# A change to a kernel

A Trainium2 kernel in Tile for eight cores. Each change is traced through the code before it is run; then its result is given, and at the end why.

## The inputs

From the reference program:

~~~python
kernel_name = 'mk_macaron_d2_jaxref_r8_f5cf4f'
~~~

The reference program's inputs, by name, type and shape, before any split over the cores:

~~~text
L0_attn_x: bfloat16 [16, 256, 128]
L0_attn_Wqa: bfloat16 [128, 64]
L0_attn_Wqb: bfloat16 [64, 128]
L0_attn_Wkva: bfloat16 [128, 32]
L0_attn_Wkvb: bfloat16 [32, 64]
L0_attn_Wout: bfloat16 [128, 128]
L0_attn_bout: bfloat16 [128]
L0_ffn_w_gate: bfloat16 [352, 128]
L0_ffn_w_up: bfloat16 [352, 128]
L0_ffn_w_down: bfloat16 [128, 352]
L1_attn_Wqkv: bfloat16 [128, 384]
L1_attn_bqkv: bfloat16 [384]
L1_attn_Wout: bfloat16 [128, 128]
L1_attn_bout: bfloat16 [128]
L1_ffn_router_w: bfloat16 [8, 128]
L1_ffn_w_gate: bfloat16 [8, 128, 512]
L1_ffn_w_up: bfloat16 [8, 128, 512]
L1_ffn_w_down: bfloat16 [8, 512, 128]
~~~

## The kernel

This version passes the check below.

~~~python
import numpy as np
from concourse import mybir
import concourse.bass as bass
F32 = mybir.dt.float32
F32R = mybir.dt.float32r
F16 = mybir.dt.float16
BF16 = mybir.dt.bfloat16
I16 = mybir.dt.int16
OP = mybir.AluOpType
ACT = mybir.ActivationFunctionType
AX = mybir.AxisListType
def input_shard_spec():
    return {"L0_attn_x": (("core_a", "core_b", "hbm"), None, None)}
def _host_consts():
    d = 8
    inv_freq = (1.0 / 10000.0 ** (np.arange(0, d, 2, dtype=np.float32) / d)).astype(np.float32)
    t = np.arange(256, dtype=np.float32)
    fr = np.outer(t, inv_freq).astype(np.float32)
    cos, sin = np.cos(fr), np.sin(fr)
    tab = np.zeros((128, 2, 16), np.float32)
    for tt in range(2):
        c, s = cos[tt * 128:(tt + 1) * 128], sin[tt * 128:(tt + 1) * 128]
        tab[:, tt, 0:8:2] = c
        tab[:, tt, 1:8:2] = c
        tab[:, tt, 8:16:2] = -s
        tab[:, tt, 9:16:2] = s
    return tab.reshape(128, 32)
def kernel(tc, ins, outs):
    nc = tc.nc
    import ml_dtypes
    V, S, G, T = nc.vector, nc.scalar, nc.gpsimd, nc.tensor
    ident_d = nc.inline_tensor(np.eye(128, dtype=np.float32).astype(ml_dtypes.bfloat16), name="ident_c")
    identf_d = nc.inline_tensor(np.eye(128, dtype=np.float32), name="identf_c")
    identh_d = nc.inline_tensor(np.eye(128, dtype=np.float16), name="identh_c")
    rope_d = nc.inline_tensor(_host_consts(), name="rope_c")
    sel = np.zeros((8, 8, 128), np.float32)
    for e in range(8):
        sel[e, e, :] = 1.0
    sel_d = nc.inline_tensor(sel.reshape(8, 1024).astype(ml_dtypes.bfloat16), name="sel_c")
    kk, qq = np.meshgrid(np.arange(128), np.arange(128), indexing="xy")
    NEG = -30000.0
    msk = np.zeros((128, 2, 128), np.float32)
    msk[:, 0, :] = np.where(kk > qq, NEG, 0.0)
    msk[:, 1, :] = np.where(kk < qq, NEG, 0.0)
    msk_d = nc.inline_tensor(msk.reshape(128, 256), name="mask_c")
    import contextlib
    st = contextlib.ExitStack()
    with st:
        cp = st.enter_context(tc.sbuf_pool(name="const", bufs=1))
        wk = st.enter_context(tc.sbuf_pool(name="work", bufs=1))
        ps = st.enter_context(tc.psum_pool(name="psum", bufs=2))
        def sb(shape, dt, name):
            return cp.tile(shape, dt, name=name)
        x_bf = sb([128, 4, 128], BF16, "x_bf")
        nc.sync.dma_start(out=x_bf[:], in_=ins["L0_attn_x"].rearrange("b (t p) e -> p (b t) e", p=128))
        wgu_n = sb([88, 8, 128], BF16, "wgu_n")
        nc.scalar.dma_start(out=wgu_n[:, 0:4, :], in_=ins["L0_ffn_w_gate"].rearrange("(c p) h -> p c h", p=88))
        nc.scalar.dma_start(out=wgu_n[:, 4:8, :], in_=ins["L0_ffn_w_up"].rearrange("(c p) h -> p c h", p=88))
        wd_n = sb([128, 352], BF16, "wd_n")
        nc.sync.dma_start(out=wd_n[:], in_=ins["L0_ffn_w_down"][:, :])
        ident = sb([128, 128], BF16, "ident")
        nc.sync.dma_start(out=ident[:], in_=ident_d[:, :])
        identh = sb([128, 128], F16, "identh")
        nc.sync.dma_start(out=identh[:], in_=identh_d[:, :])
        identf = sb([128, 128], F32, "identf")
        nc.sync.dma_start(out=identf[:], in_=identf_d[:, :])
        rope = sb([128, 2, 16], F32, "rope")
        nc.sync.dma_start(out=rope[:], in_=rope_d[:, :].rearrange("p (t c) -> p t c", t=2))
        wqa = sb([128, 64], BF16, "wqa")
        nc.sync.dma_start(out=wqa[:], in_=ins["L0_attn_Wqa"][:, :])
        wqb = sb([64, 128], BF16, "wqb")
        nc.sync.dma_start(out=wqb[:], in_=ins["L0_attn_Wqb"][:, :])
        wkva = sb([128, 32], BF16, "wkva")
        nc.sync.dma_start(out=wkva[:], in_=ins["L0_attn_Wkva"][:, :])
        wkvb = sb([32, 64], BF16, "wkvb")
        nc.sync.dma_start(out=wkvb[:], in_=ins["L0_attn_Wkvb"][:, :])
        wo0 = sb([128, 128], BF16, "wo0")
        nc.sync.dma_start(out=wo0[:], in_=ins["L0_attn_Wout"][:, :])
        bo0 = sb([1, 128], BF16, "bo0")
        nc.sync.dma_start(out=bo0[:], in_=ins["L0_attn_bout"][None, :])
        wqkv1 = sb([128, 384], BF16, "wqkv1")
        nc.sync.dma_start(out=wqkv1[:], in_=ins["L1_attn_Wqkv"][:, :])
        bq1 = sb([1, 384], BF16, "bq1")
        nc.sync.dma_start(out=bq1[:], in_=ins["L1_attn_bqkv"][None, :])
        wo1 = sb([128, 128], BF16, "wo1")
        nc.sync.dma_start(out=wo1[:], in_=ins["L1_attn_Wout"][:, :])
        bo1 = sb([1, 128], BF16, "bo1")
        nc.sync.dma_start(out=bo1[:], in_=ins["L1_attn_bout"][None, :])
        rw = sb([8, 128], BF16, "rw")
        nc.sync.dma_start(out=rw[:], in_=ins["L1_ffn_router_w"][:, :])
        selt = sb([128, 8, 128], BF16, "selt")
        G.memset(selt[:], 0.0)
        nc.sync.dma_start(out=selt[0:8], in_=sel_d[:, :].rearrange("k (e m) -> k e m", e=8))
        maskt = sb([128, 2, 128], F32, "maskt")
        nc.sync.dma_start(out=maskt[:], in_=msk_d[:, :].rearrange("p (t c) -> p t c", t=2))
        mwg = sb([128, 8, 512], BF16, "mwg")
        mwu = sb([128, 8, 512], BF16, "mwu")
        mwd = sb([128, 8, 4, 128], BF16, "mwd")
        for h in range(2):
            es = slice(4 * h, 4 * h + 4)
            nc.sync.dma_start(out=mwg[:, es, :], in_=ins["L1_ffn_w_gate"][es].rearrange("e k f -> k e f"))
            nc.sync.dma_start(out=mwu[:, es, :], in_=ins["L1_ffn_w_up"][es].rearrange("e k f -> k e f"))
            nc.sync.dma_start(out=mwd[:, es], in_=ins["L1_ffn_w_down"][es].rearrange("e (c p) d -> p e c d", p=128))
        ones = sb([128, 512], BF16, "ones")
        V.memset(ones[:], 1.0)
        nhalf = sb([128, 4], F32, "nhalf")
        V.memset(nhalf[:], -0.5)
        zrow = sb([128, 256], BF16, "zrow")
        V.memset(zrow[:], 0.0)
        def bc(ap, n):
            return ap.unsqueeze(len(ap.shape)).to_broadcast(list(ap.shape) + [n])
        def quant(src, dst, P, nb, tag, floor=1e-12, bufs=1):
            amax = wk.tile([128, nb], F32, name="q_amax", tag=tag + "a", bufs=bufs)[:P]
            V.tensor_reduce(out=amax, in_=src, axis=AX.X, op=OP.max, apply_absolute_value=True)
            V.tensor_scalar(out=amax, in0=amax, scalar1=1.0 / 6.0, scalar2=floor, op0=OP.mult, op1=OP.max)
            inv = wk.tile([128, nb], F32, name="q_inv", tag=tag + "i", bufs=bufs)[:P]
            V.tensor_scalar(out=inv, in0=amax, scalar1=1.0 + 2.0 ** -16, scalar2=None, op0=OP.mult)
            V.reciprocal(out=inv, in_=inv)
            xn = wk.tile([128, nb, 16], F32, name="q_xn", tag={"wq1": "P0", "wq2": "P1"}.get(tag, tag + "x"), bufs=bufs)[:P]
            V.tensor_tensor(out=xn, in0=src, in1=bc(inv, 16), op=OP.mult)
            m = wk.tile([128, nb, 16], BF16, name="q_m", tag="slt" if tag[0] == "w" else tag + "m", bufs=2 if tag[0] == "w" else 1)[:P]
            V.tensor_scalar(out=m.bitcast(I16), in0=xn.bitcast(I16)[:, :, 1::2], scalar1=0x7F80, scalar2=None, op0=OP.bitwise_and)
            V.tensor_scalar(out=m, in0=m, scalar1=1.0, scalar2=96.0, op0=OP.max, op1=OP.mult)
            t = wk.tile([128, nb, 16], BF16, name="q_t", tag="sl2" if tag[0] == "w" else tag + "t", bufs=2 if tag[0] == "w" else 1)[:P]
            V.tensor_tensor(out=t, in0=xn, in1=m, op=OP.add)
            V.tensor_tensor(out=t, in0=t, in1=m, op=OP.subtract)
            V.tensor_tensor(out=dst, in0=t, in1=bc(amax, 16), op=OP.mult)
        wgu_q = wk.tile([128, 8, 128], F32, name="wgu_q", tag="QK10")[:88]
        quant(wgu_n[:].rearrange("p c (b k) -> p (c b) k", k=16), wgu_q.rearrange("p c (b k) -> p (c b) k", k=16), 88, 64, "wq1", bufs=1)
        wd_q = sb([128, 352], BF16, "wd_q")
        quant(wd_n[:].rearrange("p (b k) -> p b k", k=16), wd_q[:].rearrange("p (b k) -> p b k", k=16), 128, 22, "wq2", bufs=1)
        wguT = sb([128, 2, 352], F32R, "wguT")
        for c in range(8):
            pt = ps.tile([128, 88], F32, name="pt", tag="big", bufs=3)
            T.transpose(pt[:], wgu_q[:, c, :], identf[:88, :88])
            S.copy(out=wguT[:, c // 4, (c % 4) * 88:(c % 4) * 88 + 88], in_=pt[:])
        wdT = sb([128, 3, 128], BF16, "wdT")
        CH = [(0, 128), (128, 128), (256, 96)]
        for c, (o, n) in enumerate(CH):
            pt = ps.tile([128, 128], BF16, name="pt", tag="big", bufs=3)
            T.transpose(pt[:n, :], wd_q[:, o:o + n], ident[:])
            S.copy(out=wdT[:n, c, :], in_=pt[:n, :])
        w0 = sb([128, 192], F32R, "w0")
        pt = ps.tile([128, 128], BF16, name="pt", tag="big", bufs=3)
        T.transpose(pt[:64, :], wqa[:], ident[:])
        wqaT = sb([64, 128], BF16, "wqaT")
        S.copy(out=wqaT[:], in_=pt[:64, :])
        pt = ps.tile([128, 128], BF16, name="pt", tag="big", bufs=3)
        T.transpose(pt[:32, :], wkva[:], ident[:])
        wkvaT = sb([32, 128], BF16, "wkvaT")
        S.copy(out=wkvaT[:], in_=pt[:32, :])
        pw = ps.tile([128, 512], F32, name="pw", tag="acc")
        T.matmul(pw[:, 0:128], wqaT[:], wqb[:], start=True, stop=True)
        S.copy(out=w0[:, 0:128], in_=pw[:, 0:128])
        pw = ps.tile([128, 512], F32, name="pw", tag="acc")
        T.matmul(pw[:, 0:64], wkvaT[:], wkvb[:], start=True, stop=True)
        S.copy(out=w0[:, 128:192].rearrange("p (c f) -> p f c", c=2), in_=pw[:, 0:64].rearrange("p (f c) -> p f c", c=2))
        wqk1 = sb([128, 2, 4, 4, 32], BF16, "wqk1")
        G.memset(wqk1[:], 0.0)
        bqk1 = sb([128, 2, 4, 4, 32], BF16, "bqk1")
        G.memset(bqk1[:], 0.0)
        for c in range(2):
            G.tensor_copy(out=wqk1[:, c, :, :, 0:8], in_=wqkv1[:, c * 128:(c + 1) * 128].rearrange("p (i j d) -> p i j d", i=4, j=4))
            G.tensor_copy(out=bqk1[0:1, c, :, :, 0:8], in_=bq1[:, c * 128:(c + 1) * 128].rearrange("p (i j d) -> p i j d", i=4, j=4))
        pbv = ps.tile([128, 512], F32, name="pbv", tag="acc")
        T.matmul(pbv[:, 0:128], bq1[:, 256:384], ones[0:1, 0:128], start=True, stop=True)
        bvb = sb([128, 128], BF16, "bvb")
        V.tensor_copy(out=bvb[:], in_=pbv[:, 0:128])
        bout = sb([128, 2, 128], F32, "bout")
        pbo = ps.tile([128, 512], F32, name="pbo", tag="acc")
        T.matmul(pbo[:, 0:128], ones[0:1, 0:128], bo0[:], start=True, stop=True)
        V.tensor_copy(out=bout[:, 0, :], in_=pbo[:, 0:128])
        pbo = ps.tile([128, 512], F32, name="pbo", tag="acc")
        T.matmul(pbo[:, 0:128], ones[0:1, 0:128], bo1[:], start=True, stop=False)
        T.matmul(pbo[:, 0:128], bvb[:], wo1[:], start=False, stop=True)
        V.tensor_copy(out=bout[:, 1, :], in_=pbo[:, 0:128])
        pt = ps.tile([128, 128], BF16, name="pt", tag="big", bufs=3)
        T.transpose(pt[:, 0:8], rw[:], ident[:8, :8])
        rwT = sb([128, 8], BF16, "rwT")
        S.copy(out=rwT[:], in_=pt[:, 0:8])
        qpad = [sb([128, 2, 5, 4, 32], F16, f"qpad{b}") for b in range(2)]
        vaug0 = [sb([128, 2, 4, 9], F16, f"vaug0{b}") for b in range(2)]
        vaug1 = [sb([128, 2, 16, 9], F16, f"vaug1{b}") for b in range(2)]
        for b in range(2):
            G.memset(qpad[b][:], 0.0)
            G.memset(vaug0[b][:], 1.0)
            G.memset(vaug1[b][:], 1.0)
        cwTs = [sb([128, 256], BF16, f"cwT{b}") for b in range(2)]
        for b in range(2):
            G.memset(cwTs[b][:], 0.0)
        lall = sb([128, 4, 32], F32, "lall")
        log = {}
        def note(key, ins):
            log.setdefault(key, []).append(ins)
        def after(x, y):
            tc.add_manual_dep(x.ins, y.ins.name, mybir.DependencyInfo(mybir.DependencyClass.NoSync, mybir.DependencyReason.DATA), reason="table order")
        def wt(shape, dt, name, b, bufs=1):
            return wk.tile(shape, dt, name=name, tag=f"{name}{b}", bufs=bufs)
        def big(shape, dt, name):
            return ps.tile(shape, dt, name=name, tag="big", bufs=3)
        def acc(shape, dt, name):
            return ps.tile(shape, dt, name=name, tag="acc", bufs=2)
        def lnorm(xin, b, dt):
            stt = wt([128, 2, 6], F32, "ln_st", b)
            mv = wt([128, 2, 2], F32, "ln_mv", b)
            for i in range(2):
                V.bn_stats(out=stt[:, i, :], in_=xin[:, i, :])
            for i in range(2):
                V.bn_aggr(out=mv[:, i, :], in_=stt[:, i, :])
            rs = wt([128, 2], F32, "ln_rs", b)
            V.tensor_scalar(out=rs[:], in0=mv[:, :, 1], scalar1=1e-5, scalar2=None, op0=OP.add)
            G.tensor_tensor(out=rs[:], in0=rs[:], in1=nhalf[:, 0:2], op=OP.pow)
            xn = wt([128, 2, 128], dt, "ln_xn" + ("f" if dt == F32 else "b"), b)
            for i in range(2):
                V.tensor_scalar(out=xn[:, i, :], in0=xin[:, i, :], scalar1=mv[:, i, 0:1], scalar2=rs[:, i:i + 1], op0=OP.subtract, op1=OP.mult)
            return xn
        def transp(src, b, f32):
            pt = big([128, 256], F32 if f32 else BF16, "ptx")
            for i in range(2):
                T.transpose(pt[:, i * 128:(i + 1) * 128], src[:, i, :], identf[:] if f32 else ident[:])
            o = wt([128, 256], F32R if f32 else BF16, "xT" + ("f" if f32 else "b"), b)
            S.copy(out=o[:], in_=pt[:])
            return o
        def ffn(b, xin, xout):
            xn = lnorm(xin, b, F32)
            yield
            xq = wt([128, 2, 128], F32, "xq", b)
            quant(xn[:].rearrange("p n (b k) -> p (n b) k", k=16), xq[:].rearrange("p n (b k) -> p (n b) k", k=16), 128, 16, f"qx{b}")
            yield
            xqT = transp(xq, b, True)
            h = wt([128, 2, 352], F32, "ffn_h", b)
            for i in range(2):
                gu = big([128, 2, 512], F32, "gu")
                for c in range(2):
                    T.matmul(gu[:, c, 0:352], xqT[:, i * 128:(i + 1) * 128], wguT[:, c, :], start=True, stop=True)
                th = wt([128, 352], F32, "ffn_t", b, 2)
                S.activation(out=th[:], in_=gu[:, 0, 0:352], func=ACT.Tanh, scale=0.5)
                V.scalar_tensor_tensor(out=h[:, i, :], in0=th[:], scalar=1.0, in1=gu[:, 0, 0:352], op0=OP.add, op1=OP.mult)
                V.tensor_tensor(out=h[:, i, :], in0=h[:, i, :], in1=gu[:, 1, 0:352], op=OP.mult)
                yield
            hq = wt([128, 2, 352], BF16, "ffn_hq", b)
            hqT = wt([128, 2, 3, 128], BF16, "ffn_hqT", b)
            for i in range(2):
                quant(h[:, i].rearrange("p (b k) -> p b k", k=16), hq[:, i].rearrange("p (b k) -> p b k", k=16), 128, 22, f"qh{b}{i}", floor=2e-12)
                pt = big([128, 512], BF16, "pth")
                for c, (o, n) in enumerate(CH):
                    T.transpose(pt[:n, c * 128:(c + 1) * 128], hq[:, i, o:o + n], ident[:])
                S.copy(out=hqT[:, i, 0:2, :], in_=pt[:, 0:256].rearrange("p (c t) -> p c t", c=2))
                S.copy(out=hqT[:96, i, 2, :], in_=pt[:96, 256:384])
                y = acc([128, 128], F32, "ffn_y")
                for c, (o, n) in enumerate(CH):
                    T.matmul(y[:], hqT[:n, i, c, :], wdT[:n, c, :], start=(c == 0), stop=(c == 2))
                V.scalar_tensor_tensor(out=xout[:, i, :], in0=y[:], scalar=0.25, in1=xin[:, i, :], op0=OP.mult, op1=OP.add)
                yield
        def row_max(scores_for):
            mT = wk.tile([128, 4, 256], BF16, name="mT", tag="mT")
            for qb in range(2):
                mpad = wk.tile([128, 4, 4, 32], BF16, name="mpad", tag="mpad")
                V.memset(mpad[:], 0.0)
                mx = wk.tile([128, 4, 4], F32, name="mx", tag="mx")
                for i in range(4):
                    for j in range(4):
                        srow = wk.tile([128, 256], F32, name="srow", tag="srow", bufs=2)
                        nk = scores_for(qb, i, j, srow)
                        V.reduce_max(out=mx[:, i, j:j + 1], in_=srow[:, 0:nk], axis=AX.X)
                V.tensor_scalar(out=mpad[:, :, :, 0], in0=mx[:], scalar1=-1.0, scalar2=None, op0=OP.mult)
                pt = big([128, 512], BF16, "ptm")
                for i in range(4):
                    T.transpose(pt[:, i * 128:(i + 1) * 128], mpad[:, i].rearrange("p j d -> p (j d)"), ident[:])
                S.copy(out=mT[:, :, qb * 128:(qb + 1) * 128], in_=pt[:].rearrange("p (i q) -> p i q", i=4))
            return mT
        def out_proj(av, xb, xout, wo, b, slot):
            l = lall[:, slot, :]
            V.tensor_copy(out=l.rearrange("p (t h) -> p t h", t=2), in_=av[:, :, :, 8])
            r = wt([128, 32], F32, "rl", b)
            V.reciprocal(out=r[:], in_=l)
            O = wt([128, 2, 128], F16, "O", b)
            V.tensor_tensor(out=O[:].rearrange("p t (h d) -> p t h d", d=8), in0=av[:, :, :, 0:8], in1=bc(r[:].rearrange("p (t h) -> p t h", t=2), 8), op=OP.mult)
            pt = big([128, 256], F16, "pto")
            for t in range(2):
                T.transpose(pt[:, t * 128:(t + 1) * 128], O[:, t, :], identh[:])
            OT = wt([128, 256], F16, "OT", b)
            S.copy(out=OT[:], in_=pt[:])
            y = acc([128, 2, 128], F32, "yo")
            for t in range(2):
                T.matmul(y[:, t, :], OT[:, t * 128:(t + 1) * 128], wo[:], start=True, stop=True)
            V.tensor_tensor(out=xout, in0=y[:], in1=xb[:], op=OP.add)
        def attn0(b, xin, xout, safe):
            xn = lnorm(xin, b, F32)
            yield
            xnT = transp(xn, b, True)
            xb = wt([128, 2, 128], F32, "xb", b)
            G.tensor_tensor(out=xb[:], in0=xin, in1=bout[:, 0:1, :].to_broadcast([128, 2, 128]), op=OP.add)
            pq = acc([128, 2, 256], F32, "pq")
            for t in range(2):
                T.matmul(pq[:, t, 0:192], xnT[:, t * 128:(t + 1) * 128], w0[:], start=True, stop=True)
            yield
            r1 = wt([128, 2, 20, 8], F32, "rope1", b)
            r2 = wt([128, 2, 20, 8], F32, "rope2", b)
            qk = pq[:, :, 0:160].rearrange("p t (h d) -> p t h d", d=8)
            V.tensor_tensor(out=r1[:], in0=qk, in1=rope[:, :, 0:8].unsqueeze(2).to_broadcast([128, 2, 20, 8]), op=OP.mult)
            V.tensor_tensor(out=r2[:, :, :, 0:8:2], in0=qk[:, :, :, 1:8:2], in1=rope[:, :, 8:16:2].unsqueeze(2).to_broadcast([128, 2, 20, 4]), op=OP.mult)
            V.tensor_tensor(out=r2[:, :, :, 1:8:2], in0=qk[:, :, :, 0:8:2], in1=rope[:, :, 9:16:2].unsqueeze(2).to_broadcast([128, 2, 20, 4]), op=OP.mult)
            S.copy(out=vaug0[b][:, :, :, 0:8], in_=pq[:, :, 160:192].rearrange("p t (j d) -> p t j d", d=8))
            V.tensor_tensor(out=qpad[b][:, :, 4, :, 0:8], in0=r1[:, :, 16:20, :], in1=r2[:, :, 16:20, :], op=OP.add)
            QT = wt([128, 5, 256], F16, "QT0", b)
            for t in range(2):
                V.tensor_tensor(out=qpad[b][:, t, 0:4, :, 0:8].rearrange("p i j d -> p j i d"),
                                in0=r1[:, t, 0:16, :].rearrange("p (j i) d -> p j i d", j=4),
                                in1=r2[:, t, 0:16, :].rearrange("p (j i) d -> p j i d", j=4), op=OP.add)
                pt = big([128, 640], F16, "ptq")
                for i in range(5):
                    T.transpose(pt[:, i * 128:(i + 1) * 128], qpad[b][:, t, i].rearrange("p j d -> p (j d)"), identh[:])
                S.copy(out=QT[:, :, t * 128:(t + 1) * 128], in_=pt[:].rearrange("p (i q) -> p i q", i=5))
                yield
            sc = 8 ** -0.5
            mT = None
            if safe:
                def scores_for(qb, i, j, srow):
                    pS = big([128, 512], F32, "pS")
                    nk = 128 * (qb + 1)
                    T.matmul(pS[:, 0:nk], QT[32 * j:32 * j + 8, i, qb * 128:(qb + 1) * 128], QT[32 * j:32 * j + 8, 4, 0:nk], start=True, stop=True)
                    if qb:
                        V.tensor_copy(out=srow[:, 0:128], in_=pS[:, 0:128])
                    V.tensor_tensor(out=srow[:, qb * 128:qb * 128 + 128], in0=pS[:, qb * 128:qb * 128 + 128], in1=maskt[:, 0, :], op=OP.add)
                    return nk
                mT = row_max(scores_for)
            Pall = wt([128, 4, 4, 4, 128], BF16, "P", b)
            blocks = ((0, 0), (0, 1), (1, 1))
            for bi, (kb, qb) in enumerate(blocks):
                P = Pall[:, bi]
                for jj in range(2):
                    pS = big([128, 2, 512], F32, "sc0")
                    for j2 in range(2):
                        j = jj * 2 + j2
                        note(("a0p", b, safe), T.matmul(pS[:, j2, :], QT[32 * j:32 * j + 8, 4, kb * 128:(kb + 1) * 128], QT[32 * j:32 * j + 8, 0:4, qb * 128:(qb + 1) * 128], start=True, stop=not safe))
                        if safe:
                            T.matmul(pS[:, j2, :], ones[32 * j:32 * j + 1, 0:128], mT[32 * j:32 * j + 1, :, qb * 128:(qb + 1) * 128], start=False, stop=True)
                    note(("a0", b, safe), S.activation(out=P[:, jj * 2:jj * 2 + 2].rearrange("p j i q -> p j (i q)"), in_=pS[:], func=ACT.Exp, scale=sc))
                    if kb == qb:
                        pp = P[:, jj * 2:jj * 2 + 2].rearrange("p j i q -> p (j i) q")
                        G.affine_select(out=pp, in_=pp, pattern=[[0, 8], [1, 128]], compare_op=OP.is_ge, fill=0.0, base=0, channel_multiplier=-1)
                    yield
            av = acc([128, 2, 16, 16], F32, "av")
            for j in range(4):
                for i in range(4):
                    h = 4 * j + i
                    T.matmul(av[:, 0, h, 0:9], Pall[:, 0, j, i, :], vaug0[b][:, 0, j, :], start=True, stop=True)
                    T.matmul(av[:, 1, h, 0:9], Pall[:, 1, j, i, :], vaug0[b][:, 0, j, :], start=True, stop=False)
                    T.matmul(av[:, 1, h, 0:9], Pall[:, 2, j, i, :], vaug0[b][:, 1, j, :], start=False, stop=True)
                yield
            out_proj(av, xb, xout, wo0, b, b)
            yield
        def attn1(b, xin, xout, safe):
            xn = lnorm(xin, b, BF16)
            yield
            xnT = transp(xn, b, False)
            xb = wt([128, 2, 128], F32, "xb", b)
            G.tensor_tensor(out=xb[:], in0=xin, in1=bout[:, 1:2, :].to_broadcast([128, 2, 128]), op=OP.add)
            QK = wt([128, 2, 4, 256], F16, "QK1", b)
            for c in (1, 0):
                pq = big([128, 4, 256], F32, "pq1")
                for i in range(4):
                    T.matmul(pq[:, i, :], wqk1[:, c, i].rearrange("p j d -> p (j d)"), xnT[:], start=True, stop=False)
                    T.matmul(pq[:, i, :], bqk1[:, c, i].rearrange("p j d -> p (j d)"), ones[:, 0:256], start=False, stop=True)
                (S.copy if c else V.tensor_copy)(out=QK[:, c], in_=pq[:])
            pv = acc([128, 2, 128], F32, "pv1")
            for t in range(2):
                T.matmul(pv[:, t, :], xnT[:, t * 128:(t + 1) * 128], wqkv1[:, 256:384], start=True, stop=True)
            V.tensor_copy(out=vaug1[b][:, :, :, 0:8], in_=pv[:].rearrange("p t (h d) -> p t h d", d=8))
            yield
            sc = float(np.float32(1.0 / np.sqrt(128)))
            mT = None
            if safe:
                def scores_for(qb, i, j, srow):
                    pS = big([128, 512], F32, "pS")
                    T.matmul(pS[:, 0:256], QK[32 * j:32 * j + 8, 0, i, qb * 128:(qb + 1) * 128], QK[32 * j:32 * j + 8, 1, i, :], start=True, stop=True)
                    V.tensor_copy(out=srow[:, qb * 128:qb * 128 + 128], in_=pS[:, qb * 128:qb * 128 + 128])
                    o = 128 * (1 - qb)
                    V.tensor_tensor(out=srow[:, o:o + 128], in0=pS[:, o:o + 128], in1=maskt[:, qb, :], op=OP.add)
                    return 256
                mT = row_max(scores_for)
            Pall = wt([128, 2, 4, 4, 256], BF16, "P", b)
            for i0 in range(0, 4, 2):
                for kb in range(2):
                    for jj in range(2):
                        pS = big([128, 2, 2, 256], F32, "sc1")
                        for di in range(2):
                            i = i0 + di
                            for j2 in range(2):
                                j = jj * 2 + j2
                                note(("a1p", b, safe), T.matmul(pS[:, j2, di, :], QK[32 * j:32 * j + 8, 1, i, kb * 128:(kb + 1) * 128], QK[32 * j:32 * j + 8, 0, i, :], start=True, stop=not safe))
                                if safe:
                                    T.matmul(pS[:, j2, di, :], ones[32 * j:32 * j + 1, 0:128], mT[32 * j:32 * j + 1, i, :], start=False, stop=True)
                        note(("a1", b, safe), S.activation(out=Pall[:, kb, i0:i0 + 2, jj * 2:jj * 2 + 2, :].rearrange("p i j q -> p j i q"), in_=pS[:], func=ACT.Exp, scale=sc))
                        yield
                    ob = 1 - kb
                    pp = Pall[:, kb, i0:i0 + 2, :, ob * 128:(ob + 1) * 128].rearrange("p i j q -> p (i j) q")
                    sgn = 1 if kb == 0 else -1
                    G.affine_select(out=pp, in_=pp, pattern=[[0, 8], [-sgn, 128]], compare_op=OP.is_ge, fill=0.0, base=0, channel_multiplier=sgn)
            yield "s"
            av = acc([128, 2, 16, 16], F32, "av")
            for h in range(16):
                i, j = h // 4, h % 4
                for qb in range(2):
                    for kb in range(2):
                        T.matmul(av[:, qb, h, 0:9], Pall[:, kb, i, j, qb * 128:(qb + 1) * 128], vaug1[b][:, kb, h, :], start=(kb == 0), stop=(kb == 1))
                if h % 4 == 3:
                    yield
            out_proj(av, xb, xout, wo1, b, 2 + b)
            yield
        def moe(b, xin, xout, key, silu):
            xn = lnorm(xin, b, BF16)
            yield
            xnT = transp(xn, b, False)
            lg = big([128, 2, 8], F32, "lg")
            for i in range(2):
                T.matmul(lg[:, i, :], xnT[:, i * 128:(i + 1) * 128], rwT[:], start=True, stop=True)
            l = wt([128, 2, 8], F32, "l", b)
            V.tensor_copy(out=l[:], in_=lg[:])
            top = wt([128, 2, 8], F32, "top", b)
            for i in range(2):
                V.max(out=top[:, i, :], in_=l[:, i, :])
            sm = wt([128, 2], F32, "sm", b)
            V.tensor_tensor(out=sm[:], in0=top[:, :, 0], in1=top[:, :, 1], op=OP.add)
            d = wt([128, 2, 8], F32, "d", b)
            V.scalar_tensor_tensor(out=d[:], in0=l[:], scalar=2.0, in1=bc(sm[:], 8), op0=OP.mult, op1=OP.subtract)
            th = wt([128, 2, 8], F32, "th", b)
            S.activation(out=th[:], in_=d[:], func=ACT.Tanh, scale=0.5)
            mk = wt([128, 2, 8], F32, "mk", b)
            V.tensor_tensor(out=mk[:], in0=l[:], in1=top[:, :, 1:2].to_broadcast([128, 2, 8]), op=OP.is_ge)
            cw = wt([128, 2, 8], BF16, "cw", b)
            V.scalar_tensor_tensor(out=cw[:], in0=th[:], scalar=1.0, in1=mk[:], op0=OP.add, op1=OP.mult)
            pc = big([128, 256], BF16, "pc")
            for i in range(2):
                T.transpose(pc[:8, i * 128:(i + 1) * 128], cw[:, i, :], ident[:])
            cwT = cwTs[b]
            V.tensor_copy(out=cwT[0:8, :], in_=pc[:8, :])
            yield "h"
            y = acc([128, 256], F32, "moe_y")
            T.matmul(y[:], ident[:], zrow[:], start=True, stop=False, skip_group_check=True)
            xs = wt([128, 8, 256], BF16, "xs", b)
            for e in range(8):
                if e % 4 == 0:
                    pcb = big([128, 4, 256], F32, "pcb")
                    for k in range(4):
                        T.matmul(pcb[:, k, :], selt[:, e + k, :], cwT[:], start=True, stop=True)
                    V.tensor_tensor(out=xs[:, e:e + 4, :], in0=pcb[:], in1=xnT[:].unsqueeze(1).to_broadcast([128, 4, 256]), op=OP.mult)
                for c2 in range(2):
                    gu = big([128, 2, 2, 256], F32, "gum")
                    for c in range(2):
                        cc = (c2 * 2 + c) * 128
                        note((key, b, "p"), T.matmul(gu[:, 0, c, :], mwg[:, e, cc:cc + 128], xnT[:], start=True, stop=True))
                    for c in range(2):
                        cc = (c2 * 2 + c) * 128
                        note((key, b, "p"), T.matmul(gu[:, 1, c, :], mwu[:, e, cc:cc + 128], xs[:, e, :], start=True, stop=True))
                    h = wt([128, 2, 256], BF16, "hm", b, 3)
                    if silu:
                        sl = wt([128, 2, 256], BF16, "sl", b, 3)
                        note((key, b), S.activation(out=sl[:], in_=gu[:, 0], func=ACT.Silu))
                    else:
                        t1 = wk.tile([128, 2, 256], F32, name="slt", tag="slt", bufs=2)
                        S.activation(out=t1[:], in_=gu[:, 0], func=ACT.Tanh, scale=0.5)
                        sl = wk.tile([128, 2, 256], F32, name="sl2", tag="sl2", bufs=2)
                        V.scalar_tensor_tensor(out=sl[:], in0=t1[:], scalar=1.0, in1=gu[:, 0], op0=OP.add, op1=OP.mult)
                    V.tensor_tensor(out=h[:], in0=sl[:], in1=gu[:, 1], op=OP.mult)
                    for c in range(2):
                        for i in range(2):
                            T.matmul(y[:, i * 128:(i + 1) * 128], h[:, c, i * 128:(i + 1) * 128], mwd[:, e, c2 * 2 + c, :], start=False, stop=(e == 7 and c2 == 1 and c == 1), skip_group_check=True)
                    yield
            V.scalar_tensor_tensor(out=xout, in0=y[:].rearrange("p (n d) -> p n d", n=2), scalar=0.25 if silu else 0.125, in1=xin, op0=OP.mult, op1=OP.add)
            yield
        def mix(*parts):
            live = list(parts)
            while live:
                nxt = []
                for g, n, stop in live:
                    ok = True
                    for _ in range(n):
                        try:
                            y = next(g)
                        except StopIteration:
                            ok = False
                            break
                        if y is not None and y == stop:
                            ok = False
                            break
                    if ok:
                        nxt.append((g, n, stop))
                live = nxt
        xr = [sb([128, 4, 128], F32, f"xr{i}") for i in range(5)]
        finA = sb([128, 258], BF16, "finA")
        finB = sb([128, 256], BF16, "finB")
        fins = [t[:, 0:256].rearrange("p (n d) -> p n d", n=2) for t in (finA, finB)]
        every = [sb([128, 8, 258], BF16, "everyA"), sb([128, 8, 256], BF16, "everyB")]
        ov = outs[0].rearrange("(r b) (t p) e -> p r b t e", r=8, p=128)
        def sl_(t, b):
            return t[:, 2 * b:2 * b + 2, :]
        def seq(*gs):
            for g in gs:
                yield from g
        def trunk(safe):
            F1 = [ffn(b, sl_(x_bf, b), sl_(xr[0], b)) for b in range(2)]
            A0 = [attn0(b, sl_(xr[0], b), sl_(xr[1], b), safe) for b in range(2)]
            F2 = [ffn(b, sl_(xr[1], b), sl_(xr[2], b)) for b in range(2)]
            M1 = [moe(b, sl_(xr[2], b), sl_(xr[3], b), ("m1", safe), safe or b == 0) for b in range(2)]
            A1 = [attn1(b, sl_(xr[3], b), sl_(xr[4], b), safe) for b in range(2)]
            M2 = [moe(b, sl_(xr[4], b), fins[b], ("m2", safe), safe or b == 1) for b in range(2)]
            if safe:
                for b in range(2):
                    mix((seq(F1[b], A0[b], F2[b], M1[b], A1[b], M2[b]), 1, None))
                for b in range(2):
                    exchange(b)
                return
            mix((F1[0], 1, None))
            mix((A0[0], 2, None), (F1[1], 1, None))
            mix((A0[1], 2, None), (F2[0], 1, None))
            mix((M1[0], 2, None), (F2[1], 1, None))
            mix((A1[0], 1, None), (M1[1], 1, None))
            mix((A1[1], 1, None), (M2[0], 1, None))
            flag()
            exchange(0)
            mix((M2[1], 1, None))
            exchange(1)
            m1, m2 = ("m1", False), ("m2", False)
            after(log[m1, 0][0], log["a0", 1, False][-1])
            after(log[m2, 1][0], log["a1", 1, False][-1])
            after(log[m1, 0, "p"][0], log["a0p", 1, False][-1])
        def exchange(b):
            src = (finA, finB)[b]
            n = src.shape[-1]
            ev = every[b]
            with tc.collective(replica_groups=[list(range(8))], shared_outs=[ev[:]], sems=1) as cc:
                (recv,) = cc.sems
                cc.remote_dma_broadcast_einops(ev[:], src[:], remote_sem=recv, repeat="R p f -> S p R f")
                cc.wait_inc(recv, 16, acquire=[ev[:]])
            for q in range(4):
                eng = nc.sync if q % 2 else nc.scalar
                if b == 0:
                    eng = nc.sync
                for r in range(2 * q, 2 * q + 2):
                    eng.dma_start(out=ov[:, r, b], in_=ev[:, r, 0:256].rearrange("p (t e) -> p t e", t=2))
        def flag():
            okt = sb([128, 128], F32, "okt")
            okl = sb([128, 1], F32, "okl")
            lf = lall[:].rearrange("p s c -> p (s c)")
            V.tensor_scalar(out=okt[:], in0=lf, scalar1=1e-25, scalar2=None, op0=OP.is_ge)
            V.scalar_tensor_tensor(out=okt[:], in0=lf, scalar=1e25, in1=okt[:], op0=OP.is_le, op1=OP.mult)
            V.tensor_reduce(out=okl[:], in_=okt[:], axis=AX.X, op=OP.min)
            V.tensor_copy(out=finA[:, 256:258], in_=okl[:].to_broadcast([128, 2]))
        def all_ok():
            okl = sb([128, 1], F32, "okall")
            V.tensor_reduce(out=okl[:], in_=every[0][:, :, 256], axis=AX.X, op=OP.min)
            pk = big([128, 512], F32, "pk")
            onesf = sb([128, 1], F32, "onesf")
            V.memset(onesf[:], 1.0)
            T.matmul(pk[0:1, 0:1], okl[:], onesf[:], start=True, stop=True)
            nok = sb([1, 1], mybir.dt.int32, "nok")
            V.tensor_copy(out=nok[:], in_=pk[0:1, 0:1])
            return nc.values_load(nok[0:1, 0:1], min_val=0, max_val=128)
        trunk(False)
        with tc.If(all_ok() < 128):
            trunk(True)
~~~

## The check

Each version is built for the chip and then run in the instruction-level simulator with its race detector on. The run must end, and the outputs must be finite and agree with the reference within bounds. A version can fail by a data race, a semaphore race, a deadlock, NaN or inf, wrong values, a read of memory that it has not written, or a refusal by the build. The simulator fills memory that was never written with NaN and refuses most reads of bytes that still belong to an earlier tile. Tile gives a tile its slot at its first write; tiles of one tag take their slots in the order in which the code first writes them, while other ready work may be reordered; a deadlock over slots is found when the kernel is built.

## Change 1, to the kernel above

~~~diff
--- before.py
+++ after.py
@@ -131,21 +131,21 @@
         quant(wd_n[:].rearrange("p (b k) -> p b k", k=16), wd_q[:].rearrange("p (b k) -> p b k", k=16), 128, 22, "wq2", bufs=1)
         wguT = sb([128, 2, 352], F32R, "wguT")
         for c in range(8):
-            pt = ps.tile([128, 88], F32, name="pt", tag="big", bufs=3)
+            pt = ps.tile([128, 88], F32, name="pt", tag="big", bufs=6)
             T.transpose(pt[:], wgu_q[:, c, :], identf[:88, :88])
             S.copy(out=wguT[:, c // 4, (c % 4) * 88:(c % 4) * 88 + 88], in_=pt[:])
         wdT = sb([128, 3, 128], BF16, "wdT")
         CH = [(0, 128), (128, 128), (256, 96)]
         for c, (o, n) in enumerate(CH):
-            pt = ps.tile([128, 128], BF16, name="pt", tag="big", bufs=3)
+            pt = ps.tile([128, 128], BF16, name="pt", tag="big", bufs=6)
             T.transpose(pt[:n, :], wd_q[:, o:o + n], ident[:])
             S.copy(out=wdT[:n, c, :], in_=pt[:n, :])
         w0 = sb([128, 192], F32R, "w0")
-        pt = ps.tile([128, 128], BF16, name="pt", tag="big", bufs=3)
+        pt = ps.tile([128, 128], BF16, name="pt", tag="big", bufs=6)
         T.transpose(pt[:64, :], wqa[:], ident[:])
         wqaT = sb([64, 128], BF16, "wqaT")
         S.copy(out=wqaT[:], in_=pt[:64, :])
-        pt = ps.tile([128, 128], BF16, name="pt", tag="big", bufs=3)
+        pt = ps.tile([128, 128], BF16, name="pt", tag="big", bufs=6)
         T.transpose(pt[:32, :], wkva[:], ident[:])
         wkvaT = sb([32, 128], BF16, "wkvaT")
         S.copy(out=wkvaT[:], in_=pt[:32, :])
@@ -174,7 +174,7 @@
         T.matmul(pbo[:, 0:128], ones[0:1, 0:128], bo1[:], start=True, stop=False)
         T.matmul(pbo[:, 0:128], bvb[:], wo1[:], start=False, stop=True)
         V.tensor_copy(out=bout[:, 1, :], in_=pbo[:, 0:128])
-        pt = ps.tile([128, 128], BF16, name="pt", tag="big", bufs=3)
+        pt = ps.tile([128, 128], BF16, name="pt", tag="big", bufs=6)
         T.transpose(pt[:, 0:8], rw[:], ident[:8, :8])
         rwT = sb([128, 8], BF16, "rwT")
         S.copy(out=rwT[:], in_=pt[:, 0:8])
@@ -197,7 +197,7 @@
         def wt(shape, dt, name, b, bufs=1):
             return wk.tile(shape, dt, name=name, tag=f"{name}{b}", bufs=bufs)
         def big(shape, dt, name):
-            return ps.tile(shape, dt, name=name, tag="big", bufs=3)
+            return ps.tile(shape, dt, name=name, tag="big", bufs=6)
         def acc(shape, dt, name):
             return ps.tile(shape, dt, name=name, tag="acc", bufs=2)
         def lnorm(xin, b, dt):
@@ -230,13 +230,14 @@
             xqT = transp(xq, b, True)
             h = wt([128, 2, 352], F32, "ffn_h", b)
             for i in range(2):
-                gu = big([128, 2, 512], F32, "gu")
-                for c in range(2):
-                    T.matmul(gu[:, c, 0:352], xqT[:, i * 128:(i + 1) * 128], wguT[:, c, :], start=True, stop=True)
+                g = big([128, 352], F32, "fg")
+                T.matmul(g[:], xqT[:, i * 128:(i + 1) * 128], wguT[:, 0, :], start=True, stop=True)
+                u = big([128, 352], F32, "fu")
+                T.matmul(u[:], xqT[:, i * 128:(i + 1) * 128], wguT[:, 1, :], start=True, stop=True)
                 th = wt([128, 352], F32, "ffn_t", b, 2)
-                S.activation(out=th[:], in_=gu[:, 0, 0:352], func=ACT.Tanh, scale=0.5)
-                V.scalar_tensor_tensor(out=h[:, i, :], in0=th[:], scalar=1.0, in1=gu[:, 0, 0:352], op0=OP.add, op1=OP.mult)
-                V.tensor_tensor(out=h[:, i, :], in0=h[:, i, :], in1=gu[:, 1, 0:352], op=OP.mult)
+                S.activation(out=th[:], in_=g[:], func=ACT.Tanh, scale=0.5)
+                V.scalar_tensor_tensor(out=h[:, i, :], in0=th[:], scalar=1.0, in1=g[:], op0=OP.add, op1=OP.mult)
+                V.tensor_tensor(out=h[:, i, :], in0=h[:, i, :], in1=u[:], op=OP.mult)
                 yield
             hq = wt([128, 2, 352], BF16, "ffn_hq", b)
             hqT = wt([128, 2, 3, 128], BF16, "ffn_hqT", b)
@@ -329,18 +330,16 @@
             blocks = ((0, 0), (0, 1), (1, 1))
             for bi, (kb, qb) in enumerate(blocks):
                 P = Pall[:, bi]
-                for jj in range(2):
-                    pS = big([128, 2, 512], F32, "sc0")
-                    for j2 in range(2):
-                        j = jj * 2 + j2
-                        note(("a0p", b, safe), T.matmul(pS[:, j2, :], QT[32 * j:32 * j + 8, 4, kb * 128:(kb + 1) * 128], QT[32 * j:32 * j + 8, 0:4, qb * 128:(qb + 1) * 128], start=True, stop=not safe))
-                        if safe:
-                            T.matmul(pS[:, j2, :], ones[32 * j:32 * j + 1, 0:128], mT[32 * j:32 * j + 1, :, qb * 128:(qb + 1) * 128], start=False, stop=True)
-                    note(("a0", b, safe), S.activation(out=P[:, jj * 2:jj * 2 + 2].rearrange("p j i q -> p j (i q)"), in_=pS[:], func=ACT.Exp, scale=sc))
+                for j in range(4):
+                    pS = big([128, 512], F32, "sc0")
+                    note(("a0p", b, safe), T.matmul(pS[:], QT[32 * j:32 * j + 8, 4, kb * 128:(kb + 1) * 128], QT[32 * j:32 * j + 8, 0:4, qb * 128:(qb + 1) * 128], start=True, stop=not safe))
+                    if safe:
+                        T.matmul(pS[:], ones[32 * j:32 * j + 1, 0:128], mT[32 * j:32 * j + 1, :, qb * 128:(qb + 1) * 128], start=False, stop=True)
+                    note(("a0", b, safe), S.activation(out=P[:, j].rearrange("p i q -> p (i q)"), in_=pS[:], func=ACT.Exp, scale=sc))
                     if kb == qb:
-                        pp = P[:, jj * 2:jj * 2 + 2].rearrange("p j i q -> p (j i) q")
-                        G.affine_select(out=pp, in_=pp, pattern=[[0, 8], [1, 128]], compare_op=OP.is_ge, fill=0.0, base=0, channel_multiplier=-1)
-                    yield
+                        G.affine_select(out=P[:, j], in_=P[:, j], pattern=[[0, 4], [1, 128]], compare_op=OP.is_ge, fill=0.0, base=0, channel_multiplier=-1)
+                    if j % 2:
+                        yield
             av = acc([128, 2, 16, 16], F32, "av")
             for j in range(4):
                 for i in range(4):
@@ -359,11 +358,12 @@
             G.tensor_tensor(out=xb[:], in0=xin, in1=bout[:, 1:2, :].to_broadcast([128, 2, 128]), op=OP.add)
             QK = wt([128, 2, 4, 256], F16, "QK1", b)
             for c in (1, 0):
-                pq = big([128, 4, 256], F32, "pq1")
-                for i in range(4):
-                    T.matmul(pq[:, i, :], wqk1[:, c, i].rearrange("p j d -> p (j d)"), xnT[:], start=True, stop=False)
-                    T.matmul(pq[:, i, :], bqk1[:, c, i].rearrange("p j d -> p (j d)"), ones[:, 0:256], start=False, stop=True)
-                (S.copy if c else V.tensor_copy)(out=QK[:, c], in_=pq[:])
+                for i0 in (0, 2):
+                    pq = big([128, 2, 256], F32, "pq1")
+                    for i in (i0, i0 + 1):
+                        T.matmul(pq[:, i - i0, :], wqk1[:, c, i].rearrange("p j d -> p (j d)"), xnT[:], start=True, stop=False)
+                        T.matmul(pq[:, i - i0, :], bqk1[:, c, i].rearrange("p j d -> p (j d)"), ones[:, 0:256], start=False, stop=True)
+                    (S.copy if c else V.tensor_copy)(out=QK[:, c, i0:i0 + 2], in_=pq[:])
             pv = acc([128, 2, 128], F32, "pv1")
             for t in range(2):
                 T.matmul(pv[:, t, :], xnT[:, t * 128:(t + 1) * 128], wqkv1[:, 256:384], start=True, stop=True)
@@ -384,16 +384,15 @@
             for i0 in range(0, 4, 2):
                 for kb in range(2):
                     for jj in range(2):
-                        pS = big([128, 2, 2, 256], F32, "sc1")
-                        for di in range(2):
-                            i = i0 + di
+                        for i in (i0, i0 + 1):
+                            pS = big([128, 2, 256], F32, "sc1")
                             for j2 in range(2):
                                 j = jj * 2 + j2
-                                note(("a1p", b, safe), T.matmul(pS[:, j2, di, :], QK[32 * j:32 * j + 8, 1, i, kb * 128:(kb + 1) * 128], QK[32 * j:32 * j + 8, 0, i, :], start=True, stop=not safe))
+                                note(("a1p", b, safe), T.matmul(pS[:, j2, :], QK[32 * j:32 * j + 8, 1, i, kb * 128:(kb + 1) * 128], QK[32 * j:32 * j + 8, 0, i, :], start=True, stop=not safe))
                                 if safe:
-                                    T.matmul(pS[:, j2, di, :], ones[32 * j:32 * j + 1, 0:128], mT[32 * j:32 * j + 1, i, :], start=False, stop=True)
-                        note(("a1", b, safe), S.activation(out=Pall[:, kb, i0:i0 + 2, jj * 2:jj * 2 + 2, :].rearrange("p i j q -> p j i q"), in_=pS[:], func=ACT.Exp, scale=sc))
-                        yield
+                                    T.matmul(pS[:, j2, :], ones[32 * j:32 * j + 1, 0:128], mT[32 * j:32 * j + 1, i, :], start=False, stop=True)
+                            note(("a1", b, safe), S.activation(out=Pall[:, kb, i, jj * 2:jj * 2 + 2, :], in_=pS[:], func=ACT.Exp, scale=sc))
+                            yield
                     ob = 1 - kb
                     pp = Pall[:, kb, i0:i0 + 2, :, ob * 128:(ob + 1) * 128].rearrange("p i j q -> p (i j) q")
                     sgn = 1 if kb == 0 else -1
@@ -409,6 +408,10 @@
                     yield
             out_proj(av, xb, xout, wo1, b, 2 + b)
             yield
+        def warm(y, w, n):
+            w = w[:, 0:min(128, w.shape[-1])]
+            for _ in range(n):
+                T.matmul(y[0:w.shape[-1]], w, zrow[:], start=True, stop=False, skip_group_check=True)
         def moe(b, xin, xout, key, silu):
             xn = lnorm(xin, b, BF16)
             yield
@@ -416,6 +419,8 @@
             lg = big([128, 2, 8], F32, "lg")
             for i in range(2):
                 T.matmul(lg[:, i, :], xnT[:, i * 128:(i + 1) * 128], rwT[:], start=True, stop=True)
+            y = acc([128, 256], F32, "moe_y")
+            warm(y, xnT, 12)
             l = wt([128, 2, 8], F32, "l", b)
             V.tensor_copy(out=l[:], in_=lg[:])
             top = wt([128, 2, 8], F32, "top", b)
@@ -436,34 +441,34 @@
                 T.transpose(pc[:8, i * 128:(i + 1) * 128], cw[:, i, :], ident[:])
             cwT = cwTs[b]
             V.tensor_copy(out=cwT[0:8, :], in_=pc[:8, :])
+            warm(y, cw[:].rearrange("p i e -> p (i e)"), 4)
             yield "h"
-            y = acc([128, 256], F32, "moe_y")
-            T.matmul(y[:], ident[:], zrow[:], start=True, stop=False, skip_group_check=True)
             xs = wt([128, 8, 256], BF16, "xs", b)
             for e in range(8):
-                if e % 4 == 0:
-                    pcb = big([128, 4, 256], F32, "pcb")
-                    for k in range(4):
+                if e % 2 == 0:
+                    pcb = big([128, 2, 256], F32, "pcb")
+                    for k in range(2):
                         T.matmul(pcb[:, k, :], selt[:, e + k, :], cwT[:], start=True, stop=True)
-                    V.tensor_tensor(out=xs[:, e:e + 4, :], in0=pcb[:], in1=xnT[:].unsqueeze(1).to_broadcast([128, 4, 256]), op=OP.mult)
+                    V.tensor_tensor(out=xs[:, e:e + 2, :], in0=pcb[:], in1=xnT[:].unsqueeze(1).to_broadcast([128, 2, 256]), op=OP.mult)
                 for c2 in range(2):
-                    gu = big([128, 2, 2, 256], F32, "gum")
+                    g = big([128, 2, 256], F32, "gm")
                     for c in range(2):
                         cc = (c2 * 2 + c) * 128
-                        note((key, b, "p"), T.matmul(gu[:, 0, c, :], mwg[:, e, cc:cc + 128], xnT[:], start=True, stop=True))
+                        note((key, b, "p"), T.matmul(g[:, c, :], mwg[:, e, cc:cc + 128], xnT[:], start=True, stop=True))
+                    u = big([128, 2, 256], F32, "um")
                     for c in range(2):
                         cc = (c2 * 2 + c) * 128
-                        note((key, b, "p"), T.matmul(gu[:, 1, c, :], mwu[:, e, cc:cc + 128], xs[:, e, :], start=True, stop=True))
+                        note((key, b, "p"), T.matmul(u[:, c, :], mwu[:, e, cc:cc + 128], xs[:, e, :], start=True, stop=True))
                     h = wt([128, 2, 256], BF16, "hm", b, 3)
                     if silu:
                         sl = wt([128, 2, 256], BF16, "sl", b, 3)
-                        note((key, b), S.activation(out=sl[:], in_=gu[:, 0], func=ACT.Silu))
+                        note((key, b), S.activation(out=sl[:], in_=g[:], func=ACT.Silu))
                     else:
                         t1 = wk.tile([128, 2, 256], F32, name="slt", tag="slt", bufs=2)
-                        S.activation(out=t1[:], in_=gu[:, 0], func=ACT.Tanh, scale=0.5)
+                        S.activation(out=t1[:], in_=g[:], func=ACT.Tanh, scale=0.5)
                         sl = wk.tile([128, 2, 256], F32, name="sl2", tag="sl2", bufs=2)
-                        V.scalar_tensor_tensor(out=sl[:], in0=t1[:], scalar=1.0, in1=gu[:, 0], op0=OP.add, op1=OP.mult)
-                    V.tensor_tensor(out=h[:], in0=sl[:], in1=gu[:, 1], op=OP.mult)
+                        V.scalar_tensor_tensor(out=sl[:], in0=t1[:], scalar=1.0, in1=g[:], op0=OP.add, op1=OP.mult)
+                    V.tensor_tensor(out=h[:], in0=sl[:], in1=u[:], op=OP.mult)
                     for c in range(2):
                         for i in range(2):
                             T.matmul(y[:, i * 128:(i + 1) * 128], h[:, c, i * 128:(i + 1) * 128], mwd[:, e, c2 * 2 + c, :], start=False, stop=(e == 7 and c2 == 1 and c == 1), skip_group_check=True)
~~~

### Trace

1. The hunks in order.
 - Setup and `big`: tag "big" goes from `bufs=3` to `bufs=6`.
 - ffn: `gu` [128,2,512] becomes `g` and `u`, [128,352] each.
 - attn0: `sc0` [128,2,512] becomes one [128,512] tile per j, with `exp` and `affine_select` per j.
 - attn1: `pq1` is halved to [128,2,256], and `sc1` goes from [128,2,2,256] (j2, di, q) to [128,2,256] (j2, q), one per i.
 - New `warm`. In moe, `y` moves ahead of the `yield "h"` and is zeroed by `warm`; the `ident`×`zrow` matmul is removed; `pcb` is halved; `gum` becomes `gm` and `um`.

2. PSUM space. The largest "big" tiles now are `sc0`, `pS` and `pk` at 512×4 = 2048 B, and `pq1`, `sc1`, `pcb`, `gm`, `um` at 2×256×4 = 2048 B. `ptq` is 640×2 = 1280 B and `fg` is 352×4 = 1408 B. Each takes one bank, so six slots are six banks. "acc" holds two tiles of at most 2048 B (`av` is 2·16·16·4 = 2048). The total is 8 banks of 8, as before with 3×2+2.

3. Ffn. `T.matmul(g[:], xqT..., wguT[:, 0, :])` writes 352 fp32 columns in one bank, and `u` lies in another bank. ScalarE and VectorE read `g`, then VectorE reads `u`. Shapes are [128,352] throughout. The last VectorE instruction takes `h` from SBUF and `u` from PSUM, so it has one PSUM input. Nothing is wrong there.

4. Attn0. For bi=0, j=0 the matmul contracts partitions 0..7 into a bank of its own; j=1 contracts partitions 32..39 into the next slot's bank; j=3 uses 96..103 in another. Each bank sees one row tile per lifetime. `P[:, j]` is [128,4,128], flattened to 512 for the `exp`, and pattern [[0,4],[1,128]] covers 4×128. `if j % 2: yield` leaves two yields per block. With `safe`, the K=1 matmul uses `ones[32 * j:...]`, on the same row tile as its partner. This hunk holds.

5. Attn1, `pq1`. For c=1, i0=0: i=0 goes to columns 0..255 and i=1 to 256..511 of one bank. Every matmul contracts 128 partitions (`wqk1` and `bqk1` are both 128-partition tiles), so one row tile of full height is used. The copy fills `QK[:, c, 0:2]`, then `QK[:, c, 2:4]`. All four i are written before use.

6. Attn1, `sc1`. Before: `pS[:, j2, di, :]` of [128,2,2,256] F32. The j2 step is 2·256·4 = 2048 B, a whole bank, so bank 0 took only j=2jj and bank 1 only j=2jj+1. After: `pS[:, j2, :]` of [128,2,256]. The j2 step is 1024 B, so both j land in one bank, bytes 0..1023 and 1024..2047.
 First trip, i0=0, kb=0, jj=0, i=0: j=0 has operands `QK[0:8, ...]`, which is row tile 0; j=1 has `QK[32:40, ...]`, which is row tile 32. Both write all 128 output partitions, 256 fp32 columns each. Middle trip, jj=1: j=2 at partitions 64..71 and j=3 at 96..103, again in one bank. Last trip, i=3, kb=1, jj=1: the same pair.

7. Does anything order the two matmuls beyond the TensorE queue? In the fast trunk (`safe` False) they are consecutive matmuls to one tile with no reader between; the `exp` comes after both. Tile leaves two TensorE instructions with queue order only, so it adds no wait between them. The Trainium skill's PSUM page states that different row tiles may not access one bank at the same time and that software must keep them apart. Its measurement is a PSUM_COLLISION error for two TensorE writes from different row tiles into one bank × quadrant, at 4 or more fp32 columns. Here there are 256 columns and four shared quadrants.

8. Could queue order still separate them? The Trainium skill's TensorE page says that matmuls on different row groups run concurrently, starting about 4 ns apart. The j=0 matmul streams 256 columns, over 100 ns even at 2.4 GHz. The two writes therefore overlap in one bank. The suspicion stands: a PSUM bank conflict, on each of the 16 `sc1` tiles per batch.

9. `warm`. First call: `w = xnT[:, 0:128]` BF16 and `zrow` [128,256] give `y[0:128]` as zeros with `start=True`. `xnT` is written by `S.copy` in `transp`, and `zrow` in setup. Second call: `cw` flattened is [128,16], so `y[0:16]` is rewritten with zero. Its `start=True` clears bits in quadrant 0 of the bank. Partitions 16..31 hold zeros from the first call, so overwrite and accumulate agree. Both calls contract 128 partitions, so there is no second row tile. The later `start=False` matmuls meet zeros everywhere, which also covers the removed `ident` matmul.

10. "acc" slots with `y` taken earlier. In `mix((A1[0], 1, None), (M1[1], 1, None))`, `pv1` is written and read within A1's second chunk, before `y` in the same round. Later `y` and `av` are live together; `yo` is first written after the last read of `av` by the `O` product. With F2[1], `ffn_y` lives inside one chunk beside `y`. At most two are live in code order, so no wait cycle forms.

11. Moe. `pcb` at e=0,2,4,6 fills `xs[:, e:e+2]` before `um` at e and e+1 reads it. `gm`, `um` and `pcb` contract 128 partitions. `note` still logs the keys (`m1`,0), (`m2`,1) and "p", so the `after` lines find their entries, and each target is earlier in code order.

12. Weighing. Space, zeroing of `y`, slots and shapes all close. The `sc1` layout puts two row tiles into one bank with adjacent matmuls and nothing between them, from the first score tile of A1[0] in the fast trunk, on every schedule that keeps them adjacent. Wrong values would come only behind that. The forecast is a PSUM bank conflict reported as a race.

Verdict before the run: it fails with a data race (chance of passing: 10 in 100).

### Result

The version failed with a data race.

~~~text
concourse.bass_interp.WorkerRaceCondition: Worker process crashed during simulation: 1 (exit code 1), 2 (exit code 1), 3 (exit code 1), 4 (exit code 1), 5 (exit code 1), 6 (exit code 1), 7 (exit code 1), 8 (exit code 1)
Worker 1 raised bass_rust.PsumBankConflict: PSUM bank conflict (core 0): PE WRITE(sc1_1419) and the earlier PE WRITE(sc1_1419) both use PSUM bank 4, partitions 0-31, and nothing orders them: the earlier instruction is PE instruction #858 and engine PE is only synchronized with PE instructions through #820. PSUM collision: two Tensor Engine matmuls from different row tiles (stationary operands at SBUF partitions 0 and 32, tiling mode 32x128) write the same PSUM bank quadrant (partitions 0-127 and 0-127) without ordering. The PE array runs different row tiles of one tiling mode concurrently; on  [cut]
Prior Instruction I-1420 :  PE Matmult out=[dt.float32@sc1_1419_set:[[512, 128], [1, 256]]] in=[dt.float16@QK1_1345_set:[[2048, 8], [1, 256]], dt.float16@QK1_1345_set+1024:[[2048, 8], [1, 128]]] start_tensor_calc=True stop_tensor_calc=True tile_size=(32, 128) tile_position=(0, 0) ldweights=False  layer=timed_kernel
Current Instruction I-1421 :  PE Matmult out=[dt.float32@sc1_1419_set+256:[[512, 128], [1, 256]]] in=[dt.float16@QK1_1345_set+65536:[[2048, 8], [1, 256]], dt.float16@QK1_1345_set+66560:[[2048, 8], [1, 128]]] start_tensor_calc=True stop_tensor_calc=True tile_size=(32, 128) tile_position=(32, 0) ldweights=False  update:S[PE_88]+=6 layer=timed_kernel
Prior Instruction Traceback:
File "kernel.py", line 566, in kernel
trunk(False)
File "kernel.py", line 524, in trunk
mix((A1[0], 1, None), (M1[1], 1, None))
File "kernel.py", line 486, in mix
y = next(g)
File "kernel.py", line 391, in a
~~~

## Trying a fix

Steps 6 to 8 found this fault: I-1420 and I-1421 are the j=0 and j=1 matmuls into `sc1_1419`, row tiles 0 and 32 at offsets 0 and +256, both in bank 4. A repair must keep each tile to one j; pairing two i values does.

~~~diff
--- before.py
+++ after.py
@@ -385,12 +385,12 @@
                 for kb in range(2):
                     for jj in range(2):
-                        for i in (i0, i0 + 1):
+                        for j in (jj * 2, jj * 2 + 1):
                             pS = big([128, 2, 256], F32, "sc1")
-                            for j2 in range(2):
-                                j = jj * 2 + j2
-                                note(("a1p", b, safe), T.matmul(pS[:, j2, :], QK[32 * j:32 * j + 8, 1, i, kb * 128:(kb + 1) * 128], QK[32 * j:32 * j + 8, 0, i, :], start=True, stop=not safe))
+                            for di in range(2):
+                                i = i0 + di
+                                note(("a1p", b, safe), T.matmul(pS[:, di, :], QK[32 * j:32 * j + 8, 1, i, kb * 128:(kb + 1) * 128], QK[32 * j:32 * j + 8, 0, i, :], start=True, stop=not safe))
                                 if safe:
-                                    T.matmul(pS[:, j2, :], ones[32 * j:32 * j + 1, 0:128], mT[32 * j:32 * j + 1, i, :], start=False, stop=True)
-                            note(("a1", b, safe), S.activation(out=Pall[:, kb, i, jj * 2:jj * 2 + 2, :], in_=pS[:], func=ACT.Exp, scale=sc))
+                                    T.matmul(pS[:, di, :], ones[32 * j:32 * j + 1, 0:128], mT[32 * j:32 * j + 1, i, :], start=False, stop=True)
+                            note(("a1", b, safe), S.activation(out=Pall[:, kb, i0:i0 + 2, j, :], in_=pS[:], func=ACT.Exp, scale=sc))
                             yield
                     ob = 1 - kb
~~~

Each `sc1` tile now takes only one j, so one row tile writes its bank, and reuse of a slot waits for the `exp`. The count stays 16 tiles of 2048 B per batch, six banks for "big" and two for "acc". `Pall[:, kb, i0:i0 + 2, j, :]` matches the [128,2,256] input. The stop came before most moe work, so a fault around `warm` or early `y` could still show; the zeroing argument makes that unlikely. Chance of passing: 88 in 100.

The patched version passed the check.

The run confirms that one j per `sc1` tile clears the reported conflict, and that the rest of change 1 passes with it in simulation; the patched version was not run on a chip. The patch cures the fault without adding a wait. It is not the only repair, although the try says that a repair must keep each tile to one j: making the second matmul wait for the first to complete would also meet the rule. It gives up only the pairing of two j per `exp`, and keeps 16 one-bank tiles per batch. No run tested `warm` or the early `y` alone.

## Why change 1 failed

The deciding rule is on the Trainium skill's PSUM page and in the message: different row tiles of one tiling mode may not write one bank quadrant unordered, and software must keep them apart. Before the change the j2 step was a whole bank, so each j had its own bank.

A chip would be harmed: the page measured `PSUM_COLLISION`, error 1004, at 4 or more fp32 columns, and there are 256 here. This kernel was not run on one.

The trace in hindsight. The forecast was right, and steps 6, 7 and 8 decided it. The count of 16 `sc1` tiles per batch recounts as 2·2·2·2. One statement is false, without effect on the verdict: step 10 has `y` and `av` live together. The `yield` now stands inside the loop over `i`, so A1 has 16 score chunks, and in code order `av` is first written in round 20 of the mix, after the last read of `y` in round 19. The patched version keeps that count of chunks. It also keeps the bank count, the `warm` zeroing and the early `y`, so in simulation the doubts of steps 2, 9 and 10 are settled.

To carry over. When the layout of a PSUM tile changes, recompute the byte step of each index and check that matmuls from different row tiles of one tiling mode do not now write the same bank and quadrant unordered; queue order on TensorE alone does not separate them.
